# Feed-forward phase: router logits of the look-ahead tiles moved partly into a down-projection bank, with PE waits, norm order and the opening weight split rearranged

A Trainium2 kernel in raw Bass, reviewed for correctness before it was run.

## The reference

~~~python
import numpy as np
import jax
import jax.numpy as jnp
def _softmax(x, axis=-1):
    return jax.nn.softmax(x, axis=axis)
def _gelu(x):
    return jax.nn.gelu(x, approximate=True)
def _silu(x):
    return jax.nn.silu(x)
def _sigmoid(x):
    return jax.nn.sigmoid(x)
def _layernorm(x, axis=-1, eps=1e-05):
    m = jnp.mean(x, axis=axis, keepdims=True)
    v = jnp.var(x, axis=axis, keepdims=True)
    return (x - m) / jnp.sqrt(v + eps)
def _scatter_add(tgt, idx, src, axis=0):
    return tgt.at[idx].add(src)
def _segment_sum(src, seg, n):
    return jax.ops.segment_sum(src, seg, n)
kernel_name = 'mk_perceiver_d1_seqx_r2_442ea6'
def setup_inputs(seed: int=0):
    np.random.seed(seed)
    _w = jnp.asarray
    def _rec_inputs():
        import jax
        import jax.numpy as jnp
        _rk = jax.random.key(seed)
        x = 7.22e-05 + 1 * jax.random.normal(jax.random.fold_in(_rk, 1), (64, 32, 512), jnp.float32)
        _lenS = 32 - jax.random.randint(jax.random.fold_in(_rk, 7), (64,), 0, max(1, 32 // 4) + 1, jnp.int32)
        _lenS2 = 257 - jax.random.randint(jax.random.fold_in(_rk, 8), (64,), 0, max(1, 257 // 4) + 1, jnp.int32)
        _ctx_1024P = jax.random.normal(jax.random.fold_in(_rk, 11), (64, 16, 512), jnp.float32)
        _ctx_1024c = jax.random.dirichlet(jax.random.fold_in(_rk, 511), 0.3 * jnp.ones((16,), jnp.float32), (64, 257))
        _ctx_1024t = jnp.einsum('bsk,bkd->bsd', _ctx_1024c, _ctx_1024P)
        _ctx_1024t = _ctx_1024t * jax.lax.rsqrt(jnp.mean(jnp.square(_ctx_1024t)) + 1e-12) * 0.953939
        ctx_1024 = -0.000514642 + 1.00011 * (_ctx_1024t + 0.3 * jax.random.normal(jax.random.fold_in(_rk, 611), (64, 257, 512), jnp.float32))
        return (x, ctx_1024)
    x, ctx_1024 = _rec_inputs()
    def _L0_xattn_setup():
        import jax, jax.numpy as jnp
        import numpy as np
        B, L_ENC, L_DEC, D = (16, 256, 128, 512)
        key = jax.random.key(seed)
        k1, k2, k3, k4, k5, k6 = jax.random.split(key, 6)
        encoder_hc = jax.random.normal(k1, (B, L_ENC, D), dtype=jnp.float32)
        decoder_hq = jax.random.normal(k2, (B, L_DEC, D), dtype=jnp.float32)
        w_sim = jax.random.normal(k3, (3 * D,), dtype=jnp.float32) * 0.02
        b_sim = jax.random.normal(k4, (1,), dtype=jnp.float32) * 0.02
        W_qv = jax.random.normal(k5, (4 * D, D), dtype=jnp.float32) * 0.02
        b_qv = jax.random.normal(k6, (D,), dtype=jnp.float32) * 0.02
        return {'encoder_hc': encoder_hc, 'decoder_hq': decoder_hq, 'w_sim': w_sim, 'b_sim': b_sim, 'W_qv': W_qv, 'b_qv': b_qv}
    _L0_xattn_all = _L0_xattn_setup()
    _L0_xattn_in = {k: v for k, v in _L0_xattn_all.items() if k in ('w_sim', 'b_sim', 'W_qv', 'b_qv')}
    del _L0_xattn_all
    def _L0_attn_setup():
        import jax, jax.numpy as jnp
        import numpy as np
        D_MODEL = 512
        N_HEADS = 16
        HEAD_DIM = D_MODEL // N_HEADS
        N_EXPERTS = 4
        HIDDEN = 4 * D_MODEL
        B, T = (1, 1024)
        def _apply_rope(x, sin, cos):
            x1, x2 = (x[..., ::2], x[..., 1::2])
            r1 = x1 * cos - x2 * sin
            r2 = x1 * sin + x2 * cos
            return jnp.stack((r1, r2), axis=-1).reshape(x.shape)
        key = jax.random.key(seed)
        ks = jax.random.split(key, 16)
        s = 0.02
        d, E, Hd = (D_MODEL, N_EXPERTS, HIDDEN)
        return {'x': jax.random.normal(ks[0], (B, T, d), dtype=jnp.float32), 'w_dw': jax.random.normal(ks[1], (d, 3), dtype=jnp.float32) * s, 'w_pw': jax.random.normal(ks[2], (d, d), dtype=jnp.float32) * s, 'w_qkv': jax.random.normal(ks[3], (3 * d, d), dtype=jnp.float32) * s, 'w_o': jax.random.normal(ks[4], (d, d), dtype=jnp.float32) * s, 'w_gate': jax.random.normal(ks[5], (d, d), dtype=jnp.float32) * s, 'b_gate': jnp.zeros((d,), dtype=jnp.float32), 'ln_g': jnp.ones((d,), dtype=jnp.float32), 'ln_b': jnp.zeros((d,), dtype=jnp.float32), 'w_moe_gate': jax.random.normal(ks[6], (E, d), dtype=jnp.float32) * s, 'w1': jax.random.normal(ks[7], (E, Hd, d), dtype=jnp.float32) * s, 'b1': jnp.zeros((E, Hd), dtype=jnp.float32), 'w2': jax.random.normal(ks[8], (E, d, Hd), dtype=jnp.float32) * s, 'b2': jnp.zeros((E, d), dtype=jnp.float32)}
    _L0_attn_all = _L0_attn_setup()
    _L0_attn_in = {k: v for k, v in _L0_attn_all.items() if k in ('w_dw', 'w_pw', 'w_qkv', 'w_o', 'w_gate', 'b_gate', 'ln_g', 'ln_b', 'w_moe_gate', 'w1', 'b1', 'w2', 'b2')}
    del _L0_attn_all
    def _L0_ffn_setup():
        import jax, jax.numpy as jnp
        import numpy as np
        N_BLOCKS = 16
        BLOCK = 128
        TOP_K = N_BLOCKS // 4
        key = jax.random.key(seed)
        ks = jax.random.split(key, 7)
        D, H = (512, 2048)
        s = lambda k, shape, scale: jax.random.normal(k, shape, dtype=jnp.float32) * scale
        return {'x': s(ks[0], (4, 2048, D), 1.0), 'w_router': s(ks[1], (D, N_BLOCKS), 0.03), 'b_router': s(ks[2], (N_BLOCKS,), 0.01), 'w1': s(ks[3], (H, D), 0.03), 'b1': s(ks[4], (H,), 0.01), 'w2': s(ks[5], (D, H), 0.03), 'b2': s(ks[6], (D,), 0.01)}
    _L0_ffn_all = _L0_ffn_setup()
    _L0_ffn_in = {k: v for k, v in _L0_ffn_all.items() if k in ('w_router', 'b_router', 'w1', 'b1', 'w2', 'b2')}
    del _L0_ffn_all
    return {'x': x, 'ctx_1024': ctx_1024, 'L0_xattn_w_sim': _L0_xattn_in['w_sim'], 'L0_xattn_b_sim': _L0_xattn_in['b_sim'], 'L0_xattn_W_qv': _L0_xattn_in['W_qv'], 'L0_xattn_b_qv': _L0_xattn_in['b_qv'], 'L0_attn_w_dw': _L0_attn_in['w_dw'], 'L0_attn_w_pw': _L0_attn_in['w_pw'], 'L0_attn_w_qkv': _L0_attn_in['w_qkv'], 'L0_attn_w_o': _L0_attn_in['w_o'], 'L0_attn_w_gate': _L0_attn_in['w_gate'], 'L0_attn_b_gate': _L0_attn_in['b_gate'], 'L0_attn_ln_g': _L0_attn_in['ln_g'], 'L0_attn_ln_b': _L0_attn_in['ln_b'], 'L0_attn_w_moe_gate': _L0_attn_in['w_moe_gate'], 'L0_attn_w1': _L0_attn_in['w1'], 'L0_attn_b1': _L0_attn_in['b1'], 'L0_attn_w2': _L0_attn_in['w2'], 'L0_attn_b2': _L0_attn_in['b2'], 'L0_ffn_w_router': _L0_ffn_in['w_router'], 'L0_ffn_b_router': _L0_ffn_in['b_router'], 'L0_ffn_w1': _L0_ffn_in['w1'], 'L0_ffn_b1': _L0_ffn_in['b1'], 'L0_ffn_w2': _L0_ffn_in['w2'], 'L0_ffn_b2': _L0_ffn_in['b2']}
def reference(x, ctx_1024, L0_xattn_w_sim, L0_xattn_b_sim, L0_xattn_W_qv, L0_xattn_b_qv, L0_attn_w_dw, L0_attn_w_pw, L0_attn_w_qkv, L0_attn_w_o, L0_attn_w_gate, L0_attn_b_gate, L0_attn_ln_g, L0_attn_ln_b, L0_attn_w_moe_gate, L0_attn_w1, L0_attn_b1, L0_attn_w2, L0_attn_b2, L0_ffn_w_router, L0_ffn_b_router, L0_ffn_w1, L0_ffn_b1, L0_ffn_w2, L0_ffn_b2):
    import jax
    import jax.numpy as jnp
    def _L0_xattn_ref(encoder_hc, decoder_hq, w_sim, b_sim, W_qv, b_qv):
        import jax, jax.numpy as jnp
        import numpy as np
        B, L_ENC, L_DEC, D = (16, 256, 128, 512)
        d = encoder_hc.shape[-1]
        w1, w2, w3 = (w_sim[:d], w_sim[d:2 * d], w_sim[2 * d:])
        Sim = (encoder_hc @ w1)[:, :, None] + (decoder_hq @ w2)[:, None, :] + jnp.einsum('bid,bjd->bij', encoder_hc * w3, decoder_hq) + b_sim[0]
        A = jax.nn.softmax(Sim, axis=2)
        hq_hat = jnp.einsum('bij,bjd->bid', A, decoder_hq)
        Batt = jax.nn.softmax(jnp.max(Sim, axis=2), axis=1)
        hc_bar = jnp.einsum('bi,bid->bd', Batt, encoder_hc)[:, None, :]
        hc_hat = jnp.broadcast_to(hc_bar, encoder_hc.shape)
        feats = jnp.concatenate([encoder_hc, hq_hat, encoder_hc * hq_hat, encoder_hc * hc_hat], axis=-1)
        hcq = feats @ W_qv + b_qv
        return hcq
    def _L0_attn_ref(x, w_dw, w_pw, w_qkv, w_o, w_gate, b_gate, ln_g, ln_b, w_moe_gate, w1, b1, w2, b2):
        import jax, jax.numpy as jnp
        import numpy as np
        D_MODEL = 512
        N_HEADS = 16
        HEAD_DIM = D_MODEL // N_HEADS
        N_EXPERTS = 4
        HIDDEN = 4 * D_MODEL
        B, T = (1, 1024)
        def _apply_rope(x, sin, cos):
            x1, x2 = (x[..., ::2], x[..., 1::2])
            r1 = x1 * cos - x2 * sin
            r2 = x1 * sin + x2 * cos
            return jnp.stack((r1, r2), axis=-1).reshape(x.shape)
        Bv, Tv, d = x.shape
        H, Dh = (N_HEADS, HEAD_DIM)
        dt = x.dtype
        xp = jnp.pad(x, ((0, 0), (2, 0), (0, 0)))
        y = xp[:, 0:Tv] * w_dw[:, 0] + xp[:, 1:Tv + 1] * w_dw[:, 1] + xp[:, 2:Tv + 2] * w_dw[:, 2]
        y = jnp.einsum('btd,ed->bte', y, w_pw)
        x = x + y
        qkv = jnp.einsum('btd,ed->bte', x, w_qkv).reshape(Bv, Tv, 3, H, Dh)
        q, k, v = (qkv[:, :, 0], qkv[:, :, 1], qkv[:, :, 2])
        inv_freq = 1.0 / 10000.0 ** (jnp.arange(0, Dh, 2, dtype=dt) / Dh)
        pos = jnp.arange(Tv, dtype=dt)
        theta = pos[:, None] * inv_freq[None, :]
        sin = jnp.sin(theta)[None, :, None, :]
        cos = jnp.cos(theta)[None, :, None, :]
        q = _apply_rope(q, sin, cos)
        k = _apply_rope(k, sin, cos)
        q_phi = jax.nn.elu(q) + 1.0
        k_phi = jax.nn.elu(k) + 1.0
        kv = k_phi[..., :, None] * v[..., None, :]
        kv_prefix = jnp.cumsum(kv, axis=1)
        k_prefix = jnp.cumsum(k_phi, axis=1)
        num = jnp.einsum('bthd,bthdm->bthm', q_phi, kv_prefix)
        denom = jnp.sum(q_phi * k_prefix, axis=-1, keepdims=True)
        attn = num / (denom + 1e-06)
        attn = attn.reshape(Bv, Tv, d)
        attn = jnp.einsum('btd,ed->bte', attn, w_o)
        delta = x - jnp.concatenate([x[:, :1], x[:, :-1]], axis=1)
        gate = jax.nn.sigmoid(jnp.einsum('btd,ed->bte', delta, w_gate) + b_gate)
        x = x + gate * attn
        mu = jnp.mean(x, axis=-1, keepdims=True)
        var = jnp.mean((x - mu) ** 2, axis=-1, keepdims=True)
        h = (x - mu) / jnp.sqrt(var + 1e-05) * ln_g + ln_b
        gw = jax.nn.softmax(jnp.einsum('btd,ed->bte', h, w_moe_gate), axis=-1)
        hid = jax.nn.silu(jnp.einsum('btd,efd->btef', h, w1) + b1)
        eo = jnp.einsum('btef,edf->bted', hid, w2) + b2
        ffn = jnp.einsum('bte,bted->btd', gw, eo)
        return x + ffn
    def _L0_ffn_ref(x, w_router, b_router, w1, b1, w2, b2):
        import jax, jax.numpy as jnp
        import numpy as np
        N_BLOCKS = 16
        BLOCK = 128
        TOP_K = N_BLOCKS // 4
        orig_shape = x.shape
        D = orig_shape[-1]
        xf = x.reshape(-1, D)
        prob = jax.nn.softmax(xf @ w_router + b_router, axis=-1)
        _, idx = jax.lax.top_k(prob, TOP_K)
        mask = (idx[:, :, None] == jnp.arange(N_BLOCKS)[None, None, :]).any(axis=1)
        mask = mask.astype(x.dtype)
        w1b = w1.reshape(N_BLOCKS, BLOCK, D)
        b1b = b1.reshape(N_BLOCKS, BLOCK)
        w2b = jnp.transpose(w2.reshape(D, N_BLOCKS, BLOCK), (1, 2, 0))
        h = jax.nn.relu(jnp.einsum('nd,ebd->neb', xf, w1b) + b1b[None])
        y = jnp.einsum('neb,ebd,ne->nd', h, w2b, mask)
        y = y + b2[None, :]
        return y.reshape(orig_shape)
    x = x + _L0_xattn_ref(_layernorm(x, axis=-1), ctx_1024, L0_xattn_w_sim, L0_xattn_b_sim, L0_xattn_W_qv, L0_xattn_b_qv)
    x = x + _L0_attn_ref(_layernorm(x, axis=-1), L0_attn_w_dw, L0_attn_w_pw, L0_attn_w_qkv, L0_attn_w_o, L0_attn_w_gate, L0_attn_b_gate, L0_attn_ln_g, L0_attn_ln_b, L0_attn_w_moe_gate, L0_attn_w1, L0_attn_b1, L0_attn_w2, L0_attn_b2)
    x = x + _L0_ffn_ref(_layernorm(x, axis=-1), L0_ffn_w_router, L0_ffn_b_router, L0_ffn_w1, L0_ffn_b1, L0_ffn_w2, L0_ffn_b2)
    return x
_drawn_inputs = setup_inputs
def setup_inputs(seed=0):
    import zlib
    import numpy as np
    out = dict(_drawn_inputs(seed))
    spreads = {'L0_attn_b_gate': (0.0, 2.0),
     'L0_attn_ln_g': (1.0, 0.6),
     'L0_attn_ln_b': (0.0, 0.516),
     'L0_attn_b1': (0.0, 0.324),
     'L0_attn_b2': (0.0, 0.1)}
    factors = {'L0_attn_w_dw': 3.623,
     'L0_attn_w_pw': 3.745,
     'L0_attn_w_gate': 12.12,
     'L0_ffn_b_router': 3.177,
     'L0_ffn_b1': 26.622,
     'L0_ffn_b2': 8.0}
    for name, (base, spread) in spreads.items():
        noise = np.random.default_rng([zlib.crc32(name.encode()), seed]).standard_normal(out[name].shape)
        drawn = base * np.exp(spread * noise) if base else spread * noise
        out[name] = jnp.asarray(drawn.astype(out[name].dtype))
    for name, factor in factors.items():
        out[name] = (out[name] * factor).astype(out[name].dtype)
    return out
~~~

## The kernel before

This version passed the check below.

Parts that the change does not touch are left out, as marked.

~~~python
from contextlib import ExitStack
import concourse.bass as bass
import numpy as np
from concourse import mybir
F32 = mybir.dt.float32
F32R = mybir.dt.float32r
BF16 = mybir.dt.bfloat16
U32 = mybir.dt.uint32
ALU = mybir.AluOpType
ACT = mybir.ActivationFunctionType
AX = mybir.AxisListType
P = 128
D = 512
DC = D // P
SEQ = 32
BATCH = 64
TOKENS = BATCH * SEQ
TILES = TOKENS // P
PER_TILE = P // SEQ
CTX = 257
CTX_CHUNKS = CTX // P
GROUP = 512
GROUPS = TOKENS // GROUP
TILES_PER_GROUP = GROUP // P
FEATS = 4 * D
FEAT_CHUNKS = FEATS // P
HEADS = 16
HEAD = D // HEADS
HEADS_PER_CHUNK = P // HEAD
CHUNK = 256
CHUNKS = TOKENS // CHUNK
CT = CHUNK // P
CSEQ = CHUNK // SEQ
EXPERTS = 4
HIDDEN = 2048
SUB = 512
FC = SUB // P
SUBS_PER_EXPERT = HIDDEN // SUB
MOE_SUBS = EXPERTS * SUBS_PER_EXPERT
FFN_SUBS = HIDDEN // SUB
SUBS = MOE_SUBS + FFN_SUBS
BLOCKS = 16
TOP_K = 4
EPS = 1e-5
DEN_EPS = 1e-6
SHUT = -(2.0 ** 127)
class Frame:
    def __init__(self, nc, stack, tag=""):
        self.nc, self.stack, self.tag = nc, stack, tag
    def sbuf(self, name, shape, dt=F32):
        return self.stack.enter_context(self.nc.sbuf_tensor(self.tag + name, shape, dt))
    def psum(self, name, shape=(P, 512)):
        return self.stack.enter_context(self.nc.psum_tensor(self.tag + name, list(shape), F32))
    def sem(self, name):
        return self.stack.enter_context(self.nc.semaphore(self.tag + name))
# ... lines 56 to 61 left out
def cross_attention(nc, dram, keep):
    with ExitStack() as stack:
# ... lines 64 to 154 left out
        QUARTERS = 4
# ... lines 156 to 202 left out
        def _(pe):
            pe.wait_ge(small_in, 16 * 5)
            def project(t, par, q, first=False):
                pe.wait_ge(split_done, QUARTERS * t + q + 1)
                if first:
                    pe.wait_ge(wq_split, QUARTERS if q else 1)
                for k in range(DC * q, DC * q + DC):
                    last = three_products(pe, ps_out[par][:], feats_hi[:, k, :], feats_lo[:, k, :],
# ... lines 211 to 318 left out
        def _(dve):
# ... lines 320 to 332 left out
            def split_lo(t, par, q):
                dve.wait_ge(hi_done, QUARTERS * t + q + 1)
                quarter = slice(DC * q, DC * (q + 1))
                dve.tensor_tensor(feats_lo[:, quarter, :], raw(q, par), feats_hi[:, quarter, :].bitcast(F32), ALU.subtract).then_inc(split_done, 1)
            def norm(t, par):
                dve.tensor_scalar(xn[par][:].rearrange("p (o n) -> p o n", o=1), x[:, bass.ds(t, 1), :], mean_var[:, bass.ds(t, 1), 0], rstd[:, bass.ds(t, 1)], ALU.subtract, ALU.mult).then_inc(xn_done, 1)
                dve.wait_ge(xn_done, t + 1)
                dve.tensor_tensor(x[:, bass.ds(t, 1), :], x[:, bass.ds(t, 1), :], b_qv[:].rearrange("p (o n) -> p o n", o=1), ALU.add).then_inc(bias_done, 1)
            def weigh(t, par):
                dve.wait_ge(hcT_done, t + 1)
# ... lines 343 to 345 left out
            def finish(t, par):
                dve.wait_ge(quarter_used, QUARTERS * (t + 1))
                dve.tensor_tensor(x[:, bass.ds(t, 1), :], ps_out[par][:].rearrange("p (o n) -> p o n", o=1), x[:, bass.ds(t, 1), :], ALU.add).then_inc(x_done, 1)
            def statistics_after(t):
                dve.bn_stats(x1_stats[:], x[:, bass.ds(t, 1), :].rearrange("p o n -> p (o n)")).then_inc(x1_stats_done, 1)
# ... lines 351 to 360 left out
            def tile(t, par, first, last_tile):
                dve.wait_ge(sim_done, t + 1)
                dve.tensor_reduce(neg_max[:], ps_sim[:, 0:CTX], AX.X, ALU.max, negate=True).then_inc(neg_max_done, 1)
                dve.wait_ge(neg_max_done, t + 1)
                dve.scalar_tensor_tensor(top[:], ps_p[:, w1_at:w1_at + 1], b_sim[:], neg_max[:], ALU.add, ALU.subtract).then_inc(top_step, 1)
                dve.wait_ge(probs_done, t + 1)
                dve.reciprocal(row_rec[:], row_sum[:])
# ... lines 368 to 415 left out
def linear_attention(nc, dram, keep):
    with ExitStack() as stack:
        fr = Frame(nc, stack, "la_")
        x, ident = keep["x"], keep["ident"]
        PW, WQ, WK, WV, WG, WO = range(6)
# ... lines 421 to 470 left out
        STEPS = CT * DC
        SMALL = 7
# ... lines 473 to 517 left out
        def _(pool):
            pool.wait_ge(s["small_in"], 16 * SMALL)
            def step(i, par, first, last):
# ... lines 521 to 538 left out
                pool.wait_ge(s["exk_step"], 2 * i + 2)
                nc.gpsimd.tensor_tensor(k[:], k[:], swap[:], ALU.add).then_inc(s["phi_k"], 1)
            chunks(pool, step)
        @block.tensor
        def _(pe):
# ... lines 544 to 560 left out
            def spread_reciprocals(i):
                pe.wait_ge(s["rec_done"], i + 1)
                for c in range(DC):
                    mm = pe.matmul(wide(ps_c)[:, c, :], spread[:, c, :], den, start=True, stop=True)
                mm.then_inc(s["spread_ps"], 1)
            def x2_transposed(i):
                pe.wait_ge(s["mix_step"], 2 * i + 2)
                for t in range(CT):
                    for c in range(DC):
                        mm = pe.transpose(ps_a[:, t, c * P:(c + 1) * P], gate[:, c, t * P:(t + 1) * P], ident[:])
                mm.then_inc(s["x2_ps"], 1)
            transpose_norm(0)
            pe.wait_ge(s["stage_lo"], PW + 1)
            pe.wait_ge(s["y_lo_done"], 1)
            project(PW, ps_b, main_hi, main_lo, s["pw_ps"])
            def step(i, par, first, last):
# ... lines 577 to 592 left out
                for t in range(CT):
                    toks = slice(t * P, (t + 1) * P)
                    for c in range(DC):
                        mm = three_products(pe, ps_d[:, t, :], main_hi[:, c, toks], main_lo[:, c, toks],
                                            w_hi[:, c, :], w_lo[:, c, :], c == 0, c == DC - 1)
                mm.then_inc(s["v_ps"], 1)
                pe.wait_ge(s["d_lo_done"], i + 1)
                pe.wait_ge(s["q_raw"], i + 1)
# ... lines 601 to 604 left out
                for t in range(CT):
                    for c in range(DC):
                        for b in range(PER_TILE):
                            rows = slice(b * SEQ, (b + 1) * SEQ)
                            mm = pe.matmul(ps_c[rows, t, c * P:(c + 1) * P], k[:, c, t * P + b * SEQ:t * P + (b + 1) * SEQ],
                                           heads[:, c, t, :, rows], start=True, stop=True)
                    mm.then_inc(s["scores_ps"], 1)
                pe.wait_ge(s["v_done"], i + 1)
                for n in range(STEPS):
# ... lines 614 to 625 left out
                    for j in range(HEADS_PER_CHUNK):
                        rows = slice(j * HEAD, (j + 1) * HEAD)
                        mm = pe.matmul(ps_a[rows, 0, toks], ones_strip[:, DC - 1 - c:DC - 1 - c + HEAD], scores[n % 2][:, j, :],
                                       start=c == 0, stop=c == DC - 1)
                    mm.then_inc(s["heads_ps"], 1)
                if last:
                    spread_reciprocals(i)
                else:
                    pe.wait_ge(s["y_lo_done"], i + 2)
                    pe.wait_ge(s["gate_done"], i + 1)
                    for e in range(DC):
                        mm = project_part(PW, ps_b, main_hi, main_lo, e)
                        if e == 1:
                            spread_reciprocals(i)
                    mm.then_inc(s["pw_ps"], 1)
                pe.wait_ge(s["a_lo_done"], i + 1)
                weight_split(WO)
# ... lines 643 to 729 left out
        def _(dve):
# ... lines 731 to 733 left out
            def weight_lo(n):
                w_hi, w_lo = weight(n)
                dve.wait_ge(s["stage_hi"], n + 1)
                dve.tensor_tensor(w_lo, stage[n % 2], w_hi.bitcast(F32), ALU.subtract).then_inc(s["stage_lo"], 1)
            def norm(i):
                for t in range(CT):
                    tile = CT * i + t
# ... lines 741 to 752 left out
            def residual(i, par):
                dve.wait_ge(s["pw_ps"], i + 1)
                dve.tensor_tensor(xc[par][:], wide(ps_b), xc[par][:], ALU.add).then_inc(s["xc_done"], 1)
                lo(main_lo, xc[par], main_hi, s["xc_hi_done"], i + 1, s["xc_lo_done"])
            def rope(i, z, n):
# ... lines 758 to 766 left out
                dve.wait_ge(s["cos_done"], 4 * i + 2 * n + 2)
                dve.tensor_tensor(z[:], part[:], swap[:], ALU.add).then_inc(s[("rope_q", "rope_k")[n]], 1)
            def mix(i, par):
                dve.wait_ge(s["wo_ps"], i + 1)
                dve.wait_ge(s["gate_done"], i + 1)
                dve.scalar_tensor_tensor(gate[:], gate[:], 1.0, wide(ps_d), ALU.add, ALU.mult).then_inc(s["mix_step"], 1)
                dve.wait_ge(s["mix_step"], 2 * i + 1)
                dve.scalar_tensor_tensor(gate[:], gate[:], 0.5, xc[par][:], ALU.mult, ALU.add).then_inc(s["mix_step"], 1)
            def x2_sum(i):
                dve.wait_ge(s["x2_done"], i + 1)
# ... lines 777 to 779 left out
                dve.wait_ge(s["x2_stats"], 2 * CT * i + CT)
                dve.tensor_tensor(x[:, tiles, :], xn[:], x[:, tiles, :], ALU.add).then_inc(s["x_done"], 1)
                for t in range(CT):
                    dve.bn_aggr(x2_mv[:, t, :], x2_stats[:, t, :]).then_inc(s["x2_stats"], 1)
# ... lines 784 to 797 left out
            def step(i, par, first, last):
# ... lines 799 to 830 left out
                dve.wait_ge(s["heads_ps"], STEPS * (i + 1))
                dve.tensor_scalar(den, ps_a[:, 0, 0:CHUNK], DEN_EPS, None, ALU.add).then_inc(s["den_done"], 1)
                dve.wait_ge(s["den_done"], i + 1)
                dve.reciprocal(den, den).then_inc(s["rec_done"], 1)
# ... lines 835 to 847 left out
def feed_forwards(nc, dram, keep, out, experts_only=False):
    with ExitStack() as stack:
# ... lines 850 to 886 left out
        def xn(i):
            return hid[:, slot(i), :]
        def h_raw(i):
            return hid[:, slot(i) + 1, :].rearrange("p (c n) -> p c n", c=DC)
        def x2_arrival(t):
            return (x_in[0], 16 * (t // 2 + 1)) if slot(t) == 0 else (x_in[1], 16 * (t // 2 + 1 if t <= TILES_PER_GROUP else t - 1))
        ps_up = [fr.psum(f"ps_up{f}") for f in range(FC)]
        ps_down = [fr.psum(f"ps_down{t}") for t in range(TILES_PER_GROUP)]
        names = ("small_in first_in w_in w_hi_done w_split b2_in b2_used xn_done xT_ps h_raw_done h_hi_done h_lo_done logit_ps "
                 "logit_done soft_step exp_done share_done up_done hid_hi_done hid_done down_done acc_done eps_set "
                 "std_done rstd_done stats_done aggr_done top_done out_left left_ps leftT_done leftT_zero x_out").split()
        s = {n: fr.sem(n) for n in names}
        x_in = [fr.sem(f"x_in{i}") for i in range(2)]
        block = stack.enter_context(nc.Block())
        last_sub = MOE_SUBS if experts_only else SUBS
        SMALL = 6
        def weights_in(sp, sub):
# ... lines 904 to 906 left out
        def _(sp):
# ... lines 908 to 911 left out
            for t, name in ((up_bias, "up_bias"), (w_router, "w_router"),
                            (shut_in, "shut"), (block_no, "block_no")):
                sp.dma_start(t[:], dram[name]).then_inc(s["small_in"], 16)
            sp.dma_start(b_router[:], dram["b_router"].partition_broadcast(P)).then_inc(s["small_in"], 16)
            sp.dma_start(down_bias[:], dram["down_bias"][0].partition_broadcast(P)).then_inc(s["small_in"], 16)
            for t in range(2, TILES):
                sp.wait_ge(s["xT_ps"], t - 1 if t <= TILES_PER_GROUP else t)
                sp.dma_start(xn(t), dram["x2"][t]).then_inc(x2_arrival(t)[0], 16)
                if t == TILES_PER_GROUP:
                    sp.wait_ge(s["w_split"], DC)
                    weights_in(sp, 1)
            with sp.Fori(0, EXPERTS) as e:
                for j in range(SUBS_PER_EXPERT):
                    sub = SUBS_PER_EXPERT * e + j
# ... lines 926 to 934 left out
            for g in range(GROUPS):
                sp.wait_ge(s["acc_done"], TILES * (last_sub - 1) + TILES_PER_GROUP * (g + 1))
                sp.dma_start(out[g * GROUP:(g + 1) * GROUP, :].rearrange("(t p) d -> p t d", p=P),
                             x[:, TILES_PER_GROUP * g:TILES_PER_GROUP * (g + 1), :]).then_inc(s["x_out"], 16)
            sp.wait_ge(s["x_out"], 16 * GROUPS)
        @block.gpsimd
        def _(pool):
            nc.gpsimd.memset(left_outT[:], 0.0).then_inc(s["leftT_zero"], 1)
        def sub_loops(eng, group):
            for j in range(1, SUBS_PER_EXPERT):
                with eng.Fori(0, GROUPS) as g:
                    group(j, j, g, 0)
            with eng.Fori(1, EXPERTS - 1) as e:
                for j in range(SUBS_PER_EXPERT):
                    with eng.Fori(0, GROUPS) as g:
                        group(SUBS_PER_EXPERT * e + j, j, g, e)
            for j in range(SUBS_PER_EXPERT):
                with eng.Fori(0, GROUPS - (j == SUBS_PER_EXPERT - 1)) as g:
                    group(SUBS_PER_EXPERT * (EXPERTS - 1) + j, j, g, EXPERTS - 1)
        def last_group(group, ahead):
            group(MOE_SUBS - 1, SUBS_PER_EXPERT - 1, GROUPS - 1, EXPERTS - 1, ahead is not None, ahead)
        ahead_of_ffn = None if experts_only else TILES
        def ffn_loops(eng, group):
            for j in range(1, FFN_SUBS):
                with eng.Fori(0, GROUPS) as g:
                    group(MOE_SUBS + j, j, g, None)
        def up_bank(f, mixed):
            return ps_up[f % (FC - 1)] if mixed else ps_up[f]
        def lead_bank(i):
            return ps_up[min(i, TILES_PER_GROUP - 1)]
        @block.tensor
        def _(pe):
            routers = ((EXPERTS, w_moe), (BLOCKS, w_router))
            def lead_turn(i):
                pe.wait_ge(s["xn_done"], i + 1)
                if i >= TILES_PER_GROUP:
                    pe.wait_ge(s["logit_done"], i)
                for c in range(DC):
                    mm = pe.transpose(lead_bank(i)[:, c * P:(c + 1) * P], xn(i)[:, c * P:(c + 1) * P], ident[:])
                mm.then_inc(s["xT_ps"], 1)
            def lead_logits(i):
                logits, w = routers[i // TILES]
                pe.wait_ge(s["h_raw_done"], i + 1)
                for c in range(DC):
                    mm = pe.matmul(lead_bank(i)[:, 0:logits], h_raw(i)[:, c, :], w[:, c, :], start=c == 0, stop=c == DC - 1)
                mm.then_inc(s["logit_ps"], 1)
            def left_transposed(g):
                pe.wait_ge(s["out_left"], g + 1)
                for u in range(TILES_PER_GROUP):
                    mm = pe.transpose(ps_up[3][0:BLOCKS, u * P:(u + 1) * P], left_out[:, u, :], ident[:])
                mm.then_inc(s["left_ps"], 1)
            def group(sub, j, g, e, mixed=False, ahead=None):
                par = j % 2
                n = GROUPS * sub + g
                pe.wait_ge(s["w_split"], DC * sub + DC)
                if mixed:
                    pe.wait_ge(s["h_lo_done"], TILES * (e is None) + TILES_PER_GROUP * (g + 1))
                def up(f):
                    cols = slice(f * P, (f + 1) * P)
                    bank = up_bank(f, mixed)
                    for c in range(DC):
                        at = bass.ds(DC * g + c, 1)
                        mm = three_products(pe, bank[:], up_hi[par][:, c, cols], up_lo[par][:, c, cols],
                                            h_hi[:, at, :].rearrange("p o n -> p (o n)"), h_lo[:, at, :].rearrange("p o n -> p (o n)"),
                                            c == 0, c == DC - 1 and e is not None)
                    if e is None:
                        if mixed and f == 0:
                            pe.wait_ge(s["leftT_done"], g + 1)
                        mm = pe.matmul(bank[:], shut[:, bass.ds(BLOCKS * g + FC * j + f, 1)].to_broadcast([P, P]),
                                       left_outT[:], start=False, stop=True)
                    mm.then_inc(s["up_done"], 1)
                def down(f):
                    pe.wait_ge(s["hid_done"], FC * n + f + 1)
                    for t in range(TILES_PER_GROUP):
                        if mixed and f == 0 and (g or e is None):
                            pe.wait_ge(s["acc_done"], TILES_PER_GROUP * (n - 1) + t + 1)
                        toks = slice(t * P, (t + 1) * P)
                        mm = three_products(pe, ps_down[t][:], hid_hi[:, f, toks], hid_lo[:, f, toks],
                                            down_hi[par][:, f, :], down_lo[par][:, f, :], f == 0, f == FC - 1)
                        if f == FC - 1:
                            mm.then_inc(s["down_done"], 1)
                def lead(step, t):
                    if ahead is not None:
                        step(ahead + t)
                up(0)
                lead(lead_turn, 0)
                up(1)
                lead(lead_logits, 0)
                lead(lead_turn, 1)
                up(2)
                lead(lead_logits, 1)
                lead(lead_turn, 2)
                down(0)
                lead(lead_logits, 2)
                lead(lead_turn, 3)
                up(3)
                lead(lead_logits, 3)
                down(1)
                down(2)
                down(3)
            def first_subset(n, sub, e):
                if n == 0:
                    lead_turn(0)
                    for t in range(TILES_PER_GROUP):
                        if t + 1 < TILES_PER_GROUP:
                            lead_turn(t + 1)
                        lead_logits(t)
                    pe.wait_ge(s["logit_done"], TILES_PER_GROUP)
                for g in range(GROUPS):
                    if e is None:
                        left_transposed(g)
                    group(sub, 0, g, e, True, TILES * n + TILES_PER_GROUP * (g + 1) if g < GROUPS - 1 else None)
            pe.wait_ge(s["first_in"], 16 * 3)
            first_subset(0, 0, 0)
            pe.wait_ge(s["logit_done"], TILES)
            sub_loops(pe, group)
            pe.wait_ge(s["small_in"], 16 * SMALL)
            last_group(group, ahead_of_ffn)
            if experts_only:
                return
            first_subset(1, MOE_SUBS, None)
            ffn_loops(pe, group)
        @block.scalar
        def _(act):
            copy = ACT.Copy
            def split_weights(sub, c, par):
                at = bass.ds(c, 1)
                if not isinstance(sub, int) or sub:
                    act.wait_ge(s["w_in"], 32 * sub)
                act.activation(up_hi[par][:, at, :], up_raw[:, at, :], copy)
# ... lines 1065 to 1070 left out
            def lead(i):
                g, t = divmod(i % TILES, TILES_PER_GROUP)
                act.wait_ge(s["xT_ps"], i + 1)
                before = i - 2 if i <= TILES_PER_GROUP else i - 1
                if before >= 0:
                    act.wait_ge(s["h_lo_done"], before + 1)
                    act.wait_ge(s["logit_ps"], before + 1)
                if i < TILES:
                    for c in range(DC):
                        a = act.activation(h_raw(i)[:, c, :], lead_bank(i)[:, c * P:(c + 1) * P], ACT.Identity,
                                           bias=ln_b[:, c:c + 1], scale=ln_g[:, c:c + 1])
                else:
                    a = act.activation(h_raw(i), lead_bank(i)[:].rearrange("p (c n) -> p c n", c=DC), copy)
                a.then_inc(s["h_raw_done"], 1)
                act.wait_ge(s["h_raw_done"], i + 1)
                act.activation(h_hi[:, DC * g:DC * (g + 1), t * P:(t + 1) * P], h_raw(i), copy).then_inc(s["h_hi_done"], 1)
            def router_exp(n, g):
                tiles = slice(TILES_PER_GROUP * g, TILES_PER_GROUP * (g + 1))
                act.wait_ge(s["soft_step"], 4 * (GROUPS * n + g) + 2)
                z = prob[:] if n else share[:, tiles, :]
                act.activation(z, z, ACT.Exp).then_inc(s["exp_done"], 1)
            def left_transposed(g):
                act.wait_ge(s["left_ps"], g + 1)
                act.activation(left_outT[SEQ * g:SEQ * g + BLOCKS, :], ps_up[3][0:BLOCKS, :], copy).then_inc(s["leftT_done"], 1)
            def group(sub, j, g, e, mixed=False, ahead=None):
                n = GROUPS * sub + g
                def hidden(f):
# ... lines 1098 to 1108 left out
                if mixed:
                    act.wait_ge(s["h_lo_done"], TILES * (e is None) + TILES_PER_GROUP)
                hidden(0)
                lead_tile(0)
                hidden(1)
                lead_tile(1)
                if not sub_is_last(sub):
                    if mixed and ahead is None:
                        act.wait_ge(s["logit_ps"], TILES * (1 + (e is None)))
                        act.wait_ge(s["h_lo_done"], TILES * (1 + (e is None)))
                    split_weights(sub + 1, g, 1 - j % 2)
                hidden(2)
                lead_tile(2)
                lead_tile(3)
                hidden(3)
                if ahead is not None:
                    router_exp(ahead // TILES, ahead % TILES // TILES_PER_GROUP)
                    if TILES <= ahead < 2 * TILES - TILES_PER_GROUP:
                        group_deviations((ahead - TILES) // TILES_PER_GROUP + 1)
            def sub_is_last(sub):
                return isinstance(sub, int) and sub == SUBS - 1
            def first_subset(n, sub, e):
                if n == 0:
                    for c in range(DC):
                        split_weights(0, c, 0)
                    act.wait_ge(s["first_in"], 16 * 3)
                    for t in range(TILES_PER_GROUP):
# ... lines 1136 to 1139 left out
                for g in range(GROUPS):
                    if e is None:
                        left_transposed(g)
                    group(sub, 0, g, e, True, TILES * n + TILES_PER_GROUP * (g + 1) if g < GROUPS - 1 else None)
            act.wait_ge(s["eps_set"], 1)
            deviations(slice(0, TILES))
# ... lines 1146 to 1150 left out
            if experts_only:
                return
            act.wait_ge(s["leftT_zero"], 1)
            first_subset(1, MOE_SUBS, None)
            ffn_loops(act, group)
        @block.vector
        def _(dve):
            dve.memset(eps[:], EPS).then_inc(s["eps_set"], 1)
            def split_weights(sub, c, par):
                at = bass.ds(c, 1)
                dve.wait_ge(s["w_hi_done"], DC * sub + c + 1)
# ... lines 1162 to 1164 left out
                dve.wait_ge(s["std_done"], count)
                dve.reciprocal(rstd[:, tiles], rstd[:, tiles]).then_inc(s["rstd_done"], 1)
            def statistics(t):
                if t:
                    dve.wait_ge(s["aggr_done"], t)
                dve.bn_stats(stats[:], x[:, t, :]).then_inc(s["stats_done"], 1)
                dve.wait_ge(s["stats_done"], t + 1)
                dve.bn_aggr(mean_var[:, t, :], stats[:]).then_inc(s["aggr_done"], 1)
            def group_statistics(g):
                for t in range(TILES_PER_GROUP * g, TILES_PER_GROUP * (g + 1)):
                    statistics(t)
                deviations(slice(TILES_PER_GROUP * g, TILES_PER_GROUP * (g + 1)), 2 + g)
            def norm(i):
                n, t = divmod(i, TILES)
                if n == 0:
                    dve.wait_ge(s["rstd_done"], 1)
                    dve.wait_ge(*x2_arrival(i))
                    src = xn(i)
                else:
                    dve.wait_ge(s["rstd_done"], 2 + t // TILES_PER_GROUP)
                    dve.wait_ge(s["xT_ps"], i)
                    src = x[:, t, :]
                dve.tensor_scalar(xn(i), src, mean_var[:, t, 0:1], rstd[:, t:t + 1], ALU.subtract, ALU.mult).then_inc(s["xn_done"], 1)
            def lead(i):
                following = norm if (i + 1) % TILES_PER_GROUP else None
                early = i < TILES_PER_GROUP
                if following and early:
                    following(i + 1)
                g, t = divmod(i % TILES, TILES_PER_GROUP)
                dve.wait_ge(s["h_hi_done"], i + 1)
                rows = (slice(None), slice(DC * g, DC * (g + 1)), slice(t * P, (t + 1) * P))
                dve.tensor_tensor(h_lo[rows], h_raw(i), h_hi[rows].bitcast(F32), ALU.subtract).then_inc(s["h_lo_done"], 1)
                if following and not early:
                    following(i + 1)
            def logits(i):
                n, t = divmod(i, TILES)
                dve.wait_ge(s["logit_ps"], i + 1)
                if n == 0:
                    dve.tensor_copy(share[:, t, :], lead_bank(i)[:, 0:EXPERTS]).then_inc(s["logit_done"], 1)
                else:
                    dve.tensor_tensor(prob[:, t % TILES_PER_GROUP, :], lead_bank(i)[:, 0:BLOCKS], b_router[:], ALU.add).then_inc(s["logit_done"], 1)
            def softmax(n, g):
                tiles = slice(TILES_PER_GROUP * g, TILES_PER_GROUP * (g + 1))
                z = prob[:] if n else share[:, tiles, :]
                step = 4 * (GROUPS * n + g)
                wide = [P, TILES_PER_GROUP, (EXPERTS, BLOCKS)[n]]
                dve.wait_ge(s["logit_done"], TILES * n + TILES_PER_GROUP * (g + 1))
                dve.tensor_reduce(soft[:, 0, tiles], z, AX.X, ALU.max).then_inc(s["soft_step"], 1)
                dve.wait_ge(s["soft_step"], step + 1)
                dve.tensor_tensor(z, z, soft[:, 0, tiles].unsqueeze(2).to_broadcast(wide), ALU.subtract).then_inc(s["soft_step"], 1)
                dve.wait_ge(s["exp_done"], GROUPS * n + g + 1)
                dve.tensor_reduce(soft[:, 1, tiles], z, AX.X, ALU.add).then_inc(s["soft_step"], 1)
                dve.wait_ge(s["soft_step"], step + 3)
                dve.reciprocal(soft[:, 1, tiles], soft[:, 1, tiles]).then_inc(s["soft_step"], 1)
                dve.wait_ge(s["soft_step"], step + 4)
                rec = soft[:, 1, tiles].unsqueeze(2).to_broadcast(wide)
                if n == 0:
                    dve.tensor_tensor(share_by[:, :, tiles].rearrange("p e t -> p t e"), z, rec, ALU.mult).then_inc(s["share_done"], 1)
                    return
                base = TOP_STEPS * g
                dve.tensor_tensor(z, z, rec, ALU.mult).then_inc(s["top_done"], 1)
                dve.wait_ge(s["top_done"], base + 1)
                for u in range(TILES_PER_GROUP):
                    a = dve.max(best[:, u, :], z[:, u, :])
                a.then_inc(s["top_done"], 1)
                dve.wait_ge(s["top_done"], base + 2)
                for u in range(TILES_PER_GROUP):
                    a = dve.max_index(best_at[:, u, :], best[:, u, :], z[:, u, :])
                a.then_inc(s["top_done"], 1)
                dve.wait_ge(s["top_done"], base + 3)
                dve.tensor_copy(spot[:], best_at[:]).then_inc(s["top_done"], 1)
                dve.wait_ge(s["top_done"], base + 4)
                dve.tensor_tensor(chosen[:], spot[:, :, 0:TOP_K].unsqueeze(2).to_broadcast([P, TILES_PER_GROUP, BLOCKS, TOP_K]),
                                  block_no[:].unsqueeze(1).unsqueeze(3).to_broadcast([P, TILES_PER_GROUP, BLOCKS, TOP_K]), ALU.is_equal).then_inc(s["top_done"], 1)
                dve.wait_ge(s["top_done"], base + 5)
                dve.tensor_reduce(z, chosen[:], AX.X, ALU.add).then_inc(s["top_done"], 1)
                dve.wait_ge(s["top_done"], base + 6)
                dve.tensor_scalar(z, z, -1.0, 1.0, ALU.mult, ALU.add).then_inc(s["out_left"], 1)
            TOP_STEPS = 6
            def group(sub, j, g, e, mixed=False, ahead=None):
                n = GROUPS * sub + g
                def hidden_lo(f):
                    dve.wait_ge(s["hid_hi_done"], FC * n + f + 1)
                    dve.tensor_tensor(hid_lo[:, f, :], hid[:, f % 2 if mixed else f, :], hid_hi[:, f, :].bitcast(F32), ALU.subtract).then_inc(s["hid_done"], 1)
                def led(step, t):
                    if ahead is not None:
                        step(ahead + t)
                hidden_lo(0)
                led(lead, 0)
                led(logits, 0)
                hidden_lo(1)
                led(lead, 1)
                led(logits, 1)
                if not (isinstance(sub, int) and sub == SUBS - 1):
                    split_weights(sub + 1, g, 1 - j % 2)
                hidden_lo(2)
                led(lead, 2)
                led(logits, 2)
                led(lead, 3)
                led(logits, 3)
                hidden_lo(3)
                if ahead is not None:
                    softmax(ahead // TILES, ahead % TILES // TILES_PER_GROUP)
                    following = ahead + TILES_PER_GROUP
                    if following % TILES:
                        if following > TILES:
                            group_statistics(following // TILES_PER_GROUP - GROUPS)
                        norm(following)
                if mixed and e is not None:
                    dve.wait_ge(s["small_in"], 16 * SMALL)
                    dve.wait_ge(s["share_done"], g + 1)
                for t in range(TILES_PER_GROUP):
                    tile = TILES_PER_GROUP * g + t
                    row = x[:, bass.ds(tile, 1), :]
                    if j == 0:
                        if e is None:
                            dve.wait_ge(s["b2_in"], 16 * EXPERTS)
                            dve.tensor_tensor(row, down_bias[:].unsqueeze(1), row, ALU.add).then_inc(s["b2_used"], 1)
                            dve.wait_ge(s["b2_used"], TILES * EXPERTS + tile + 1)
                        else:
                            if not mixed:
                                dve.wait_ge(s["b2_in"], 16 * e)
                            dve.scalar_tensor_tensor(row, down_bias[:].unsqueeze(1), share_by[:, bass.ds(e, 1), bass.ds(tile, 1)].rearrange("p a b -> p (a b)"), row, ALU.mult, ALU.add).then_inc(s["b2_used"], 1)
                            dve.wait_ge(s["b2_used"], TILES * e + tile + 1)
                    dve.wait_ge(s["down_done"], TILES_PER_GROUP * n + t + 1)
                    ps = ps_down[t][:].unsqueeze(1)
                    if e is None:
                        a = dve.tensor_tensor(row, ps, row, ALU.add)
                    else:
                        a = dve.scalar_tensor_tensor(row, ps, share_by[:, bass.ds(e, 1), bass.ds(tile, 1)].rearrange("p a b -> p (a b)"), row, ALU.mult, ALU.add)
                    a.then_inc(s["acc_done"], 1)
            def first_subset(n, sub, e):
                if n == 0:
                    norm(0)
                    for t in range(TILES_PER_GROUP):
                        lead(t)
                        logits(t)
                        split_weights(0, t, 0)
                    softmax(0, 0)
                    norm(TILES_PER_GROUP)
                for g in range(GROUPS):
                    group(sub, 0, g, e, True, TILES * n + TILES_PER_GROUP * (g + 1) if g < GROUPS - 1 else None)
            deviations(slice(0, TILES), 1)
            first_subset(0, 0, 0)
            sub_loops(dve, group)
            if not experts_only:
                dve.wait_ge(s["acc_done"], TILES * MOE_SUBS - TILES_PER_GROUP)
                group_statistics(0)
                norm(TILES)
            last_group(group, ahead_of_ffn)
            if experts_only:
                return
            first_subset(1, MOE_SUBS, None)
            ffn_loops(dve, group)
def build(nc, dram, out, phases=4):
    with ExitStack() as stack:
        fr = Frame(nc, stack)
        dram = {**dram, "x2": nc.dram_tensor("x2_scratch", [TILES, P, D], F32, kind="Internal").ap()}
        keep = {
            "x": fr.sbuf("x_res", [P, TILES, D]),
            "r_hi": fr.sbuf("r_hi", [P, FEAT_CHUNKS, D], F32R),
            "r_lo": fr.sbuf("r_lo", [P, FEAT_CHUNKS, D], F32R),
# ... lines 1327 to 1331 left out
        if phases == 1:
            dump(nc, keep["x"], out)
            return
        linear_attention(nc, dram, keep)
        if phases == 2:
            dump(nc, keep["x"], out)
            return
        feed_forwards(nc, dram, keep, out, phases == 3)
def dump(nc, x, out):
    with nc.semaphore("dump") as s, nc.Block() as block:
# ... lines 1342 to 1345 left out
def layouts(v):
# ... lines 1347 to 1369 left out
    a |= {
# ... lines 1371 to 1375 left out
        "ones_strip": np.tile((np.arange(HEAD + DC - 1) == DC - 1).astype(np.float32), (P, 1)),
# ... lines 1377 to 1383 left out
    a |= {
# ... lines 1385 to 1394 left out
        "block_no": np.tile(np.arange(BLOCKS, dtype=np.float32), (P, 1)),
    }
    return a
def kernel(**inputs):
# ... lines 1399 to 1402 left out
    dram = {name: nc.dram_tensor(name, a.shape, mybir.dt.from_np(a.dtype), kind="ExternalInput").ap()
            for name, a in arrays.items()}
    out = nc.dram_tensor("out", (TOKENS, D), F32, kind="ExternalOutput").ap()
# ... lines 1406 to 1409 left out
~~~

## The change

The change lets TensorE run ahead in the mixed groups, where the next group's four tiles are transposed and routed between up and down projections. The logits of the first two look-ahead tiles go to separate columns of `ps_down[0]`, which is idle until `down(0)`. The next transposes into `ps_up[3]` then need not wait for VectorE to read those logits. VectorE's norms are called explicitly from the group, and the opening phase runs norms and weight splits earlier so that TensorE starts sooner.

~~~diff
--- before.py
+++ after.py
@@ -961,23 +961,28 @@
         def up_bank(f, mixed):
             return ps_up[f % (FC - 1)] if mixed else ps_up[f]
         def lead_bank(i):
             return ps_up[min(i, TILES_PER_GROUP - 1)]
+        def logit_bank(i, logits):
+            u = i % TILES_PER_GROUP
+            if i >= TILES_PER_GROUP and u < 2:
+                return ps_down[0][:, u * BLOCKS:u * BLOCKS + logits]
+            return lead_bank(i)[:, 0:logits]
         @block.tensor
         def _(pe):
             routers = ((EXPERTS, w_moe), (BLOCKS, w_router))
             def lead_turn(i):
                 pe.wait_ge(s["xn_done"], i + 1)
-                if i >= TILES_PER_GROUP:
+                if i >= TILES_PER_GROUP and i % TILES_PER_GROUP in (0, 3):
                     pe.wait_ge(s["logit_done"], i)
                 for c in range(DC):
                     mm = pe.transpose(lead_bank(i)[:, c * P:(c + 1) * P], xn(i)[:, c * P:(c + 1) * P], ident[:])
                 mm.then_inc(s["xT_ps"], 1)
             def lead_logits(i):
                 logits, w = routers[i // TILES]
                 pe.wait_ge(s["h_raw_done"], i + 1)
                 for c in range(DC):
-                    mm = pe.matmul(lead_bank(i)[:, 0:logits], h_raw(i)[:, c, :], w[:, c, :], start=c == 0, stop=c == DC - 1)
+                    mm = pe.matmul(logit_bank(i, logits), h_raw(i)[:, c, :], w[:, c, :], start=c == 0, stop=c == DC - 1)
                 mm.then_inc(s["logit_ps"], 1)
             def left_transposed(g):
                 pe.wait_ge(s["out_left"], g + 1)
                 for u in range(TILES_PER_GROUP):
@@ -1004,10 +1009,12 @@
                                        left_outT[:], start=False, stop=True)
                     mm.then_inc(s["up_done"], 1)
                 def down(f):
                     pe.wait_ge(s["hid_done"], FC * n + f + 1)
+                    if ahead is not None and f == 0:
+                        pe.wait_ge(s["logit_done"], ahead + 2)
                     for t in range(TILES_PER_GROUP):
-                        if mixed and f == 0 and (g or e is None):
+                        if mixed and f == 0 and n:
                             pe.wait_ge(s["acc_done"], TILES_PER_GROUP * (n - 1) + t + 1)
                         toks = slice(t * P, (t + 1) * P)
                         mm = three_products(pe, ps_down[t][:], hid_hi[:, f, toks], hid_lo[:, f, toks],
                                             down_hi[par][:, f, :], down_lo[par][:, f, :], f == 0, f == FC - 1)
@@ -1018,8 +1025,10 @@
                         step(ahead + t)
                 up(0)
                 lead(lead_turn, 0)
                 up(1)
+                if ahead is not None and n:
+                    pe.wait_ge(s["acc_done"], TILES_PER_GROUP * (n - 1) + 1)
                 lead(lead_logits, 0)
                 lead(lead_turn, 1)
                 up(2)
                 lead(lead_logits, 1)
@@ -1185,25 +1194,19 @@
                     dve.wait_ge(s["xT_ps"], i)
                     src = x[:, t, :]
                 dve.tensor_scalar(xn(i), src, mean_var[:, t, 0:1], rstd[:, t:t + 1], ALU.subtract, ALU.mult).then_inc(s["xn_done"], 1)
             def lead(i):
-                following = norm if (i + 1) % TILES_PER_GROUP else None
-                early = i < TILES_PER_GROUP
-                if following and early:
-                    following(i + 1)
                 g, t = divmod(i % TILES, TILES_PER_GROUP)
                 dve.wait_ge(s["h_hi_done"], i + 1)
                 rows = (slice(None), slice(DC * g, DC * (g + 1)), slice(t * P, (t + 1) * P))
                 dve.tensor_tensor(h_lo[rows], h_raw(i), h_hi[rows].bitcast(F32), ALU.subtract).then_inc(s["h_lo_done"], 1)
-                if following and not early:
-                    following(i + 1)
             def logits(i):
                 n, t = divmod(i, TILES)
                 dve.wait_ge(s["logit_ps"], i + 1)
                 if n == 0:
-                    dve.tensor_copy(share[:, t, :], lead_bank(i)[:, 0:EXPERTS]).then_inc(s["logit_done"], 1)
+                    dve.tensor_copy(share[:, t, :], logit_bank(i, EXPERTS)).then_inc(s["logit_done"], 1)
                 else:
-                    dve.tensor_tensor(prob[:, t % TILES_PER_GROUP, :], lead_bank(i)[:, 0:BLOCKS], b_router[:], ALU.add).then_inc(s["logit_done"], 1)
+                    dve.tensor_tensor(prob[:, t % TILES_PER_GROUP, :], logit_bank(i, BLOCKS), b_router[:], ALU.add).then_inc(s["logit_done"], 1)
             def softmax(n, g):
                 tiles = slice(TILES_PER_GROUP * g, TILES_PER_GROUP * (g + 1))
                 z = prob[:] if n else share[:, tiles, :]
                 step = 4 * (GROUPS * n + g)
@@ -1250,16 +1253,19 @@
                     if ahead is not None:
                         step(ahead + t)
                 hidden_lo(0)
                 led(lead, 0)
+                led(norm, 1)
                 led(logits, 0)
                 hidden_lo(1)
                 led(lead, 1)
+                led(norm, 2)
                 led(logits, 1)
                 if not (isinstance(sub, int) and sub == SUBS - 1):
                     split_weights(sub + 1, g, 1 - j % 2)
                 hidden_lo(2)
                 led(lead, 2)
+                led(norm, 3)
                 led(logits, 2)
                 led(lead, 3)
                 led(logits, 3)
                 hidden_lo(3)
@@ -1295,12 +1301,17 @@
                     a.then_inc(s["acc_done"], 1)
             def first_subset(n, sub, e):
                 if n == 0:
                     norm(0)
+                    norm(1)
+                    for c in range(2):
+                        split_weights(0, c, 0)
                     for t in range(TILES_PER_GROUP):
                         lead(t)
+                        if t < 2:
+                            split_weights(0, 2 + t, 0)
+                            norm(2 + t)
                         logits(t)
-                        split_weights(0, t, 0)
                     softmax(0, 0)
                     norm(TILES_PER_GROUP)
                 for g in range(GROUPS):
                     group(sub, 0, g, e, True, TILES * n + TILES_PER_GROUP * (g + 1) if g < GROUPS - 1 else None)
~~~

## The check

The check is the build for the chip, then a run in the instruction-level simulator with its race detector on. The run must end, and the outputs must be finite and agree with the reference within bounds. The ways it can end:

A. it passes
B. a data race: two accesses to the same memory (SBUF, PSUM or DRAM) that nothing orders, a PSUM bank conflict among them
C. a semaphore race: a wait that different increments can meet, or an increment or clear that is not ordered with a wait and can change what the wait sees
D. deadlock or hang: instructions wait on each other for ever, whether the build finds the cycle, the simulator stops, or the run times out
E. NaN or inf turns up in an output or on the way
F. wrong values: finite, but they differ from the reference by more than the check allows
G. a read of memory that was never written or still holds another tile's data, or an access out of bounds
H. the build refuses the kernel: no space, an operand or instruction that the hardware rules do not allow, or a check of the builder such as low-precision accumulation
I. the chip stops the program with an error

## The review, before the run

Constants: 16 tiles, 4 per group, FC = 4. `ps_up` and `ps_down` are four banks each. A is `ahead`, n the group number.

**`ps_up[3]`, look-ahead transposes.** `lead_turn` now waits on `logit_done` only for `i % TILES_PER_GROUP in (0, 3)`.
- For u = 1 and u = 2 the bank holds only the previous transpose. ScalarE has finished reading it, because `lead_logits(i-1)` waited on `h_raw_done` ≥ i earlier on PE. The previous tile's logits are in `ps_down[0]`.
- For u = 3 the bank holds the u = 2 logits, and `logit_done` ≥ i covers their read.
- For u = 0 the same wait covers the previous group's u = 3 logits.
- `left_transposed` is covered by `out_left` before it and by `leftT_done` in `up(0)` after it. Safe.

**`ps_down[0]` against the previous group.** The last reader is the accumulation of group n-1, t = 0. The new `pe.wait_ge(s["acc_done"], TILES_PER_GROUP * (n - 1) + 1)` matches one increment per tile. For n = 63 it asks 249, and for n = 64 it asks 253. VectorE reaches these without anything from PE's group n. Safe.

**`ps_down[0]` against `down(0)`.** `pe.wait_ge(s["logit_done"], ahead + 2)` precedes the first start matmul. Both logit matmuls come earlier in PE order, so there is no cycle. The u = 2 and u = 3 logits do not touch this bank, so no start flag cuts the down accumulation. Safe.

**`ps_down[0]`, tile A against tile A+1.** This is the doubtful place. VectorE's `logits(A)` reads columns 0:16 (0:4 for the expert router). PE's `lead_logits(A+1)` writes columns 16:32 (16:20 for the expert router) of the same bank on the same partitions.

Between PE's two logit matmuls stand these waits:
- `lead_turn(A+1)` waits `xn_done` ≥ A+2. That is `norm(A+1)`, which VectorE issues before `logits(A)` (`led(norm, 1)` then `led(logits, 0)`).
- `up(2)` has no wait.
- `lead_logits(A+1)` waits `h_raw_done` ≥ A+2. ScalarE's `lead(A+1)` waits on `xT_ps`, on `h_lo_done` ≥ A+1 (again before `logits(A)`) and on `logit_ps` ≥ A+1, which is PE's own increment.

None of these implies `logit_done` ≥ A+1. The old `lead_turn` gave exactly that edge for every tile, and it is now gone for u = 1. The next `logit_done` wait on PE is in `down(0)`, after the second write.

The columns are disjoint, so no value is damaged byte for byte. A PE write and a VectorE read of one bank and quadrant are nevertheless a conflict. The Trainium skill's PSUM page says that disjoint columns of one bank still collide and that PSUM must be guarded by bank and quadrant. `up(2)` is at least twelve matmuls of 512 columns, so in time the read probably comes first, but timing orders nothing. The pair occurs in every group with `ahead`, starting with tiles 4 and 5. A detector that works on happens-before and on banks will report it. One that looks only at bytes or at actual overlap will not.

**VectorE order.** In the groups, `lead(t)`, `norm(t+1)`, `logits(t)` is the old order written out. At the opening, `norm(2)` needs `xT_ps` ≥ 1 and `norm(3)` needs `xT_ps` ≥ 2. Both turns are already enabled by `norm(0)` and `norm(1)`. PE's `lead_turn(2)` needs `norm(2)`, which precedes `logits(0)`. No deadlock.

**Weight split.** Four `w_split` increments as before, c in order 0 to 3. ScalarE issues all four high halves before its leads. SP's wait for `DC` is met earlier, still after both readers of the raw weights. Safe.

**Input slots.** The `x_in` thresholds fit even early tiles in slot 2 and odd ones in slot 0. The moved norms still wait on `x2_arrival`. Safe.

**Conditions and shapes.** `mixed and f == 0 and n` equals the old condition in every mixed call, and `n` is a Python integer there. `logit_bank` gives the same shape to writer and reader. Arithmetic is unchanged.

Least trust: `lead_logits(A+1)` into `ps_down[0]` while `logits(A)` may still be reading it.

Chances: A 0.32, B 0.59, C 0.01, D 0.03, E 0.01, F 0.02, G 0.01, H 0.01, I 0.00.

Forecast: B

## The result

The version failed with a data race.

~~~text
PsumBankConflict: PSUM bank conflict (core 0): PE WRITE(ff_ps_down0) and the earlier DVE READ(ff_ps_down0) both use PSUM bank 4, partitions 0-31, and nothing orders them: the earlier instruction is DVE instruction #840 and engine PE is only synchronized with DVE instructions through #839. Two engines may not access one 2048-byte PSUM bank within the same 32-partition quadrant at the same time, reads included and whether or not their bytes overlap (here partitions 0-127 on DVE and 0-127 on PE): the bank is one single-ported RAM per partition and the hardware does not arbitrate. On trn2 the NEFF runs to completion and NRT reports TRAINIUM_NC_ERROR_TYPE_PSUM_COLLISION (NRT_EXEC_COMPLETED_WITH_ERR, code 1004), a colliding read can return corrupted data and a colliding Activation or DVE write is mostly dropped; measured for every pairing of a PE write, an Activation read or write and a DVE read or write in one block, clean across quadrants and across banks. Order the two with a semaphore wait, or put them on different banks. (neuron-cc's scheduler fences such pairs, in a pass concourse does not run; Tile serializes the accesses to each PSUM bank.)
Prior Instruction I-8943 : DVE TensorCopy wait:S[ff_logit_ps]>=5 out=[dt.float32@ff_share_set+16:[[64, 128], [1, 4]]] in=[dt.float32@ff_ps_down0_set:[[512, 128], [1, 4]]]  update:S[ff_logit_done]++1
Current Instruction I-4002 :  PE Matmult wait:S[ff_h_raw_done]>=6 out=[dt.float32@ff_ps_down0_set+16:[[512, 128], [1, 4]]] in=[dt.float32@ff_w_moe_set:[[16, 128], [1, 4]], dt.float32@ff_hid_set+1536:[[2048, 128], [1, 128]]] start_tensor_calc=True stop_tensor_calc=False tile_size=(128, 128) tile_position=(0, 0) 
~~~

## The repair

A later version passed the same check. Against the failing version:

~~~diff
--- before.py
+++ after.py
@@ -959,19 +959,19 @@
                 with eng.Fori(0, GROUPS) as g:
                     group(MOE_SUBS + j, j, g, None)
         def up_bank(f, mixed):
             return ps_up[f % (FC - 1)] if mixed else ps_up[f]
         def lead_bank(i):
             return ps_up[min(i, TILES_PER_GROUP - 1)]
         def logit_bank(i, logits):
             u = i % TILES_PER_GROUP
             if i >= TILES_PER_GROUP and u < 2:
-                return ps_down[0][:, u * BLOCKS:u * BLOCKS + logits]
+                return ps_down[u][:, 0:logits]
             return lead_bank(i)[:, 0:logits]
         @block.tensor
         def _(pe):
             routers = ((EXPERTS, w_moe), (BLOCKS, w_router))
             def lead_turn(i):
                 pe.wait_ge(s["xn_done"], i + 1)
                 if i >= TILES_PER_GROUP and i % TILES_PER_GROUP in (0, 3):
                     pe.wait_ge(s["logit_done"], i)
                 for c in range(DC):
@@ -1021,19 +1021,19 @@
                         if f == FC - 1:
                             mm.then_inc(s["down_done"], 1)
                 def lead(step, t):
                     if ahead is not None:
                         step(ahead + t)
                 up(0)
                 lead(lead_turn, 0)
                 up(1)
                 if ahead is not None and n:
-                    pe.wait_ge(s["acc_done"], TILES_PER_GROUP * (n - 1) + 1)
+                    pe.wait_ge(s["acc_done"], TILES_PER_GROUP * (n - 1) + 2)
                 lead(lead_logits, 0)
                 lead(lead_turn, 1)
                 up(2)
                 lead(lead_logits, 1)
                 lead(lead_turn, 2)
                 down(0)
                 lead(lead_logits, 2)
                 lead(lead_turn, 3)
                 up(3)
~~~

## Which parts matter

Each of these was run through the same check:

- only the part of the repair at lines 968 to 968 (from `return ps_down[0][:, u * BLOCKS:u * BLOCKS + logits]`) of the failing version: passed the check
- only the part of the repair at lines 1030 to 1030 (from `pe.wait_ge(s["acc_done"], TILES_PER_GROUP * (n - 1) + 1)`) of the failing version: failed with a data race, as before

## Why

**The fault.** `logit_bank` returns `ps_down[0][:, u * BLOCKS:u * BLOCKS + logits]` for look-ahead tiles with u = 0 and u = 1. Two consecutive tiles therefore share one PSUM bank in different columns. In the same change, `lead_turn` waits on `logit_done` only where `i % TILES_PER_GROUP in (0, 3)`. For u = 1 this drops the wait that told TensorE the u = 0 logits had been read.

**The message decoded.**
- The VectorE copy waits for `ff_logit_ps` ≥ 5, and `logits(i)` waits for i + 1, so i = 4. Its output offset of 16 in `share` agrees: tile 4 times 4 experts.
- The TensorE matmul waits for `ff_h_raw_done` ≥ 6, so it belongs to `lead_logits(5)`. Its output offset of 16 is u = 1 times `BLOCKS`, and the set start flag makes it the c = 0 matmul.
- Tiles 4 and 5 are the first look-ahead pair, in the group with n = 0 and `ahead` = 4.

**The order of events.**
- VectorE runs `lead(4)`, `norm(5)`, `logits(4)` in that order.
- After `lead_logits(4)`, TensorE runs `lead_turn(5)`, `up(2)` and `lead_logits(5)`.
- `lead_turn(5)` waits for `xn_done` ≥ 6, which is `norm(5)`, the VectorE instruction just before the copy. "Only synchronized with DVE instructions through #839", with the copy as #840, fits that exactly. That #839 is `norm(5)` is read from the code order.
- `lead_logits(5)` waits for ScalarE. ScalarE's `lead(5)` waited for `h_lo_done` ≥ 5, which is `lead(4)`, earlier still, and for `logit_ps`, which is TensorE's own count.
- The next `logit_done` wait on TensorE stands in `down(0)`, after the write.

The old `lead_turn(5)` waited for `logit_done` ≥ 5, which is exactly the missing edge. By the code, the same gap stands in all seven groups that have an `ahead`. The tool stopped at the first.

**The repair.** `return ps_down[u][:, 0:logits]` sends u = 1 to `ps_down[1]`. Each `ps_down` tensor is 512 fp32 columns, a whole bank, so the read and the write now use different banks. This line alone passed. It cures the fault, because the conflicting pair no longer exists. The existing `pe.wait_ge(s["logit_done"], ahead + 2)` stands before every `down(0)` write of a group that has an `ahead`, so it also protects the logits in `ps_down[1]`.

Changing the `acc_done` wait from + 1 to + 2 failed alone with the same race, and the bank change passes without it. It names the previous group's t = 1 accumulation, the last reader of `ps_down[1]`. That order already exists. Before `lead_logits(A+1)`, TensorE waits for `xn_done` from `norm(A+1)`, and VectorE issues that norm in group n, after all of group n-1's accumulations. The + 2 spells the dependency out but adds nothing the check needs.

For u = 0 the + 1 wait does matter by the code. Apart from the last expert group, `norm(A)` is issued before the previous group's accumulations, so `xn_done` does not cover them. Removing that wait was not run.

**Not settled.** Restoring the `logit_done` wait for u = 1 should also order the pair, at the cost of the stall the change meant to remove (not run). The runs do not show whether the two accesses overlapped in simulated time or whether the failing version's values were right.

## On a chip

Yes, if the two accesses meet: by the Trainium skill's PSUM page, a TensorE write and a VectorE read in one bank and quadrant raise error 1004 even at disjoint columns, and the read can return wrong data, here router logits. By the code an overlap looks unlikely, since the small logit read is VectorE's next instruction after the norm that `lead_turn(A+1)` waits for, while TensorE still has to run that turn's transposes and `up(2)` and wait for ScalarE. Nothing enforces that order, and nothing shown measures it.

## The review in hindsight

The review named the cause and the letter. The deciding step was to list every wait between TensorE's two logit matmuls and ask what each implies about `logits(A)`: "None of these implies `logit_done` ≥ A+1."

It placed `norm(A+1)` one step before the copy in VectorE order, which is where the tool says the synchronisation ends. It also refused to take disjoint columns as safe, applying the bank-and-quadrant rule instead. It predicted tiles 4 and 5 as the first pair, and the message's counts confirm that.

Its remark on the twelve matmuls of `up(2)` kept apart what is likely in time from what is ordered. The one thing left open was whether the detector works on order and whole banks or on bytes and actual overlap, which explains the 0.32 left on a pass. The run contradicts no step of the trace.

## What to carry to other kernels

When a change drops a semaphore wait because a buffer has moved, list what else that wait ordered, and check the new home of the data against the next writer of the same PSUM bank. Separate columns of one bank do not separate two engines; guard by bank and 32-partition quadrant, or use another bank, as this repair did, and check that bank's own readers and writers too. Find the last instruction of the reading engine that the writer provably waits for: here it stopped one instruction short of the read.
